# Neighborhood attention with registers, followed by a top-two mixture-of-experts feedforward

A Trainium2 kernel in raw Bass, and a series of changes to it. Each change is traced through the code, then its result is given.

The kernel runs raw engine blocks ordered only by hand-placed semaphores. A first loop over 12 bands normalises the input and projects queries, keys and values. A second phase handles 36 tiles (12 bands by 3 column tiles), each with six head pairs. It computes masked scores, softmax and values, and it runs each tile's tail (output projection, norm, transpose) inside the following tile, and its gate logits at the start of the tile after that. Bank 7 of `ps` is shared by the steps of that tail, and a later phase runs a shared expert and then 88 slots of routed experts.

## The inputs

The reference program's inputs, by name, type and shape:

~~~text
x: float32 [2, 48, 48, 192]
L0_conv_registers: float32 [16, 192]
L0_conv_qkv_w: float32 [576, 192]
L0_conv_qkv_b: float32 [576]
L0_conv_out_w: float32 [192, 192]
L0_conv_out_b: float32 [192]
L0_ffn_gate_w: float32 [16, 192]
L0_ffn_w1: float32 [16, 512, 192]
L0_ffn_w2: float32 [16, 192, 512]
L0_ffn_w3: float32 [16, 512, 192]
L0_ffn_sw1: float32 [1024, 192]
L0_ffn_sw2: float32 [192, 1024]
L0_ffn_sw3: float32 [1024, 192]
~~~

## The kernel

This version passes the check below. Parts that the changes do not touch are left out, as marked.

~~~python
import concourse.bass as bass
from concourse import mybir
from contextlib import ExitStack
def metaformer_block(nc, x, kv_reg_t, wqk, bqk, wv, bv, wo, bo, gate_t, w13a, w13b, w2, sw13, sw2,
                     ident, tri, mask_q, mask_k, token_ids, iota_e, iota_s, list_init, out):
    f32, bf16, i32 = mybir.dt.float32, mybir.dt.bfloat16, mybir.dt.int32
    ALU, ACT, AX = mybir.AluOpType, mybir.ActivationFunctionType, mybir.AxisListType
    ds = bass.ds
    D, SIDE, NB = 192, 48, 12
    BAND = 8 * SIDE
    T = NB * BAND
    NT = T // 128
    QR, QC, HALO = 8, 16, 3
    KR, KC = QR + 2 * HALO, QC + 2 * HALO
    NREG, H, E = 16, 12, 16
    NKEY = KR * KC
    CH = 110
    KW = 3 * CH
    PADT = HALO * SIDE
    KC0 = [min(max(QC * c - HALO, 0), SIDE - KC) for c in range(3)]
    EX, INTER = 16, 512
    SINTER = 1024
    SLOTS = 2 * T // 128 + EX
    V4 = 4
    XW = 256
    ctx = ExitStack()
    with ctx:
        def sem(name):
            return ctx.enter_context(nc.semaphore(name))
        def sems(name, n):
            return [sem(f"{name}{i}") for i in range(n)]
        v_dram = nc.dram_tensor("v_dram", (T + 2 * PADT, D), f32).ap()
        xn_dram = nc.dram_tensor("xn_dram", (T + 128, XW), f32).ap()
        xt_dram = nc.dram_tensor("xt_dram", (96, 2, T), f32).ap()
        acc_dram = nc.dram_tensor("acc_dram", (T + 128, D), f32).ap()
        list_dram = nc.dram_tensor("list_dram", (128 * SLOTS, 2), i32).ap()
        top = nc.sbuf_usable_end // 64 * 64 - 128
        cursor = [(nc.sbuf_base + 63) // 64 * 64]
        def place(name, shape, dt, at=None):
            size = 2 if dt == bf16 else 4
            for n in shape[1:]:
                size *= n
            size = (size + 31) // 32 * 32
            where = cursor[0] if at is None else at[0]
            t = nc.alloc_sbuf_tensor_at(name, shape, dt, offset=where)
            if at is None:
                cursor[0] += size
            else:
                at[0] += size
            return t
# ... lines 51 to 148 left out
        ps = ctx.enter_context(nc.psum_tensor("ps", [128, 8, 512], f32))
# ... lines 150 to 194 left out
        b_xTps = sem("b_xTps")
        b_xTev = sem("b_xTev")
        b_gps = sem("b_gps")
        b_lg = sem("b_lg")
        b_x2st = sems("b_x2st", 3)
        b_xn2st = sems("b_xn2st", 3)
# ... lines 201 to 237 left out
        passed_pool = sem("passed_pool")
        passed_dve = sem("passed_dve")
        pair_stage = place("pair_stage", [128, 2, 2, 2], i32, [top])
        idx_stage = place("idx_stage", [128, 2, 2], i32, [top + 64])
        def patch(dram, i, c, w):
            return dram[ds(i * BAND, BAND), :].rearrange("(r c) d -> r c d", c=SIDE)[
                :, QC * c:QC * (c + 1), 0:w]
        def head(p, hh):
            h = 2 * p + hh
            return h // 4, 32 * (h % 4)
        def back(i, c):
            return (i, c - 1) if c else (i - 1, 2)
        def back2(i, c):
            return (i, 0) if c == 2 else (i - 1, c + 1)
        block = ctx.enter_context(nc.Block())
        @block.sync
        def _(sp):
            for dst, src in ((wqk_sb, wqk), (bqk_sb, bqk), (wv_sb, wv), (bv_sb, bv), (wo_sb, wo), (bo_sb, bo),
                             (gate_sb, gate_t), (ident_sb, ident), (tri_sb, tri), (maskq_sb, mask_q),
                             (ids_sb, token_ids), (iotae_sb, iota_e), (iotas_sb, iota_s), (reg_t, kv_reg_t)):
                sp.dma_start(dst[:], src).then_inc(s_const, 16)
            sp.dma_start(list_dram.rearrange("(p s) w -> p (s w)", p=128), list_init).then_inc(l_init, 16)
            def load_band(n, u, j):
                sp.wait_ge(a_norm[u], j)
                sp.dma_start(a_x[:, u, :, :], x[ds(n * BAND, BAND), :].rearrange(
                    "(s p) d -> p s d", p=128)).then_inc(a_xld[u], 16)
            with sp.Fori(0, NB // 2) as j:
                for u in range(2):
                    load_band(2 * j + u, u, j)
            sp.wait_ge(s_zero, 1)
            sp.dma_start(v_dram[0:PADT, :].rearrange("(p a) d -> p (a d)", a=2),
                         zeros[0:PADT // 2, :]).then_inc(s_pad, 16)
            sp.dma_start(v_dram[PADT + T:2 * PADT + T, :].rearrange("(p a) d -> p (a d)", a=2),
                         zeros[0:PADT // 2, :]).then_inc(s_pad, 16)
            sp.dma_start(xn_dram[T:T + 128, :], zeros[:, 0:XW]).then_inc(s_pad, 16)
            sp.dma_start(acc_dram[T:T + 128, :], zeros[:, 0:D]).then_inc(s_pad, 16)
            sp.wait_ge(r_v, 1)
            sp.wait_ge(s_kpad, 4)
            for c in range(3):
                sp.dma_start(vst[NKEY - 2 * CH:NKEY - 2 * CH + NREG, c, 2, :], reg_v[:, :]).then_inc(r_vin, 16)
            sp.wait_ge(s_pad, 64)
            for u in range(2):
                sp.wait_ge(a_vst[u], 16 * NB // 2)
            def tile_in(i, c):
                sp.wait_ge(b_S[c][1], 3 * i)
                sp.dma_start(mst[:, c, :], mask_k[:, ds((i * 3 + c) * KW, KW)]).then_inc(b_mld[c], 16)
                sp.wait_ge(b_xb[c], i)
                sp.dma_start(x_p[:, c, :], patch(x, i, c, D)).then_inc(b_xld[c], 16)
                sp.wait_ge(b_O[c][1], 3 * i)
                keys = v_dram[ds(i * BAND, KR * SIDE), :].rearrange("(r c) d -> r c d", c=SIDE)
                for k in range(3):
                    rows = min(5, KR - 5 * k)
                    sp.dma_start(vst[0:rows * KC, c, k, :],
                                 keys[5 * k:5 * k + rows, KC0[c]:KC0[c] + KC, :]).then_inc(b_vld[c], 16)
            def tile_out(i, c):
                m = 3 * i + c
                sp.wait_ge(b_x2[c], i + 1)
                sp.dma_start(patch(acc_dram, i, c, D), x2[:, c, :]).then_inc(b_x2st[c], 16)
                sp.wait_ge(b_xn2, 2 * m + 2)
                sp.dma_start(patch(xn_dram, i, c, XW), xn2[:, c, :]).then_inc(b_xn2st[c], 16)
                sp.wait_ge(b_xTev, m + 1)
                sp.dma_start(xt_dram[:, :, ds(m * 128, 128)], xn2T[:, c, :, :]).then_inc(b_xTst[c], 16)
            sp.wait_ge(r_vin, 48)
            for c in range(3):
# ... lines 302 to 310 left out
            sp.wait_ge(b_gps, NT)
            sp.wait_ge(b_lg, NT)
            for c in range(3):
                sp.wait_ge(b_x2st[c], 16 * NB)
# ... lines 315 to 318 left out
            def c_rest(n, u, j, weights):
# ... lines 320 to 322 left out
                if weights:
                    e = 2 * n
                    sp.dma_start(w13a_sb[:, ds(e, 2), :, :], w13a[:, ds(e, 2), :, :]).then_inc(d_w, 16)
                    sp.dma_start(w13b_sb[:, ds(e, 2), :], w13b[:, ds(e, 2), :]).then_inc(d_w, 16)
                    sp.dma_start(w2_sb[:, ds(e, 2), :, :], w2[:, ds(e, 2), :, :]).then_inc(d_w, 16)
                for s in range(3):
                    w = 3 * u + s
# ... lines 330 to 334 left out
            def c_step(j, weights, more):
                for u in range(2):
                    n = 2 * j + u
                    c_rest(n, u, j, weights)
                    if more:
                        sp.dma_start(c_x[:, u, :, :],
                                     xt_dram[:, :, ds((n + 2) * BAND, BAND)]).then_inc(c_xld[u], 16)
            with sp.Fori(0, EX // 4) as j:
                c_step(j, True, True)
            c_step(4, False, True)
            c_step(5, False, False)
            for v in range(V4):
# ... lines 347 to 350 left out
        def _(pool):
# ... lines 352 to 373 left out
            def root(i, c):
                pool.wait_ge(b_var, 3 * i + c + 1)
                nc.gpsimd.tensor_tensor(b_rs[:, :], b_ve[:, :], minus_half[:, 0:1], ALU.pow).then_inc(b_pow, 1)
            def stage_tile(i, c):
                pool.wait_ge(b_S[c][1], 3 * i)
                keys = kT[:, :, ds(i * BAND, KR * SIDE)].rearrange("p g (r c) -> p g r c", c=SIDE)
                nc.gpsimd.tensor_copy(kst[:, c, :, 0:NKEY].rearrange("p g (r c) -> p g r c", c=KC),
                                      keys[:, :, :, KC0[c]:KC0[c] + KC]).then_inc(b_kq[c], 1)
                q = qT[:, :, ds(i * BAND, BAND)].rearrange("p g (r c) -> p g r c", c=SIDE)
                nc.gpsimd.tensor_copy(qst[:, c, :, :].rearrange("p g (r c) -> p g r c", c=QC),
                                      q[:, :, :, QC * c:QC * (c + 1)]).then_inc(b_kq[c], 1)
                pool.wait_ge(b_xld[c], 16 * i + 16)
                pool.wait_ge(b_x2[c], i)
                nc.gpsimd.tensor_tensor(xb[:, c, :], x_p[:, c, :], bo_sb[:, :], ALU.add).then_inc(b_xb[c], 1)
# ... lines 388 to 398 left out
            with pool.Fori(0, NT // 2) as j:
                for u in range(2):
                    n = 2 * j + u
                    pool.wait_ge(l_sc[u], 32 * j)
                    nc.gpsimd.tensor_copy(idx_stage[:, u, :], pair_idx[:, ds(n, 1), :].squeeze(1)).then_inc(l_cp, 1)
                    nc.gpsimd.tensor_copy(pair_stage[:, u, :, :].rearrange("p a b -> p (a b)"), pair_val[:, ds(n, 1), :, :].rearrange("p n a b -> p (n a b)")).then_inc(l_cp, 1)
                    pool.wait_ge(l_cp, 2 * n + 2)
                    pool.sem_inc(passed_pool, 1)
                    for k in range(2):
                        nc.gpsimd.indirect_dma_start(
                            list_dram, bass.IndirectOffsetOnAxis(ap=idx_stage[:, u, k:k + 1], axis=0),
                            pair_stage[:, u, k, :], None).then_inc(l_sc[u], 16)
            for u in range(2):
                pool.wait_ge(l_sc[u], 32 * NT // 2)
# ... lines 413 to 422 left out
            def gather(j, v, g):
                pool.wait_ge(d_sc[v], 16 * g)
                nc.gpsimd.tensor_copy(gidx[:, v, :], lists[:, ds(j, 1), 0]).then_inc(d_ix, 1)
                pool.wait_ge(d_ix, j + 1)
                pool.wait_ge(d_xTps[v % 2], 2 * g + v // 2)
                pool.sem_inc(passed_pool, 1)
                nc.gpsimd.indirect_dma_start(xg[:, v, :], None, xn_dram, bass.IndirectOffsetOnAxis(
                    ap=gidx[:, v, 0:1], axis=0)).then_inc(d_g[v], 16)
            def add_rows(j, v, g, first=False):
                pool.wait_ge(d_y, j + 1)
                if not first:
                    pool.wait_ge(d_sc[(v - 1) % V4], 16 * (g if v == 0 else g + 1))
                pool.sem_inc(passed_pool, 1)
                nc.gpsimd.indirect_dma_start(acc_dram, bass.IndirectOffsetOnAxis(
                    ap=gidx[:, v, 0:1], axis=0), ys[:, v, :], None, compute_op=ALU.add).then_inc(d_sc[v], 16)
            gather(0, 0, 0)
            gather(1, 1, 0)
            def d_step(g, first, last):
                for v in range(V4):
                    j = V4 * g + v
                    if not (last and v >= V4 - 2):
                        gather(j + 2, (v + 2) % V4, g + (v + 2) // V4)
                    if v:
                        add_rows(j - 1, v - 1, g, first and v == 1)
                    elif not first:
                        add_rows(j - 1, V4 - 1, g - 1)
            d_step(0, True, False)
            with pool.Fori(1, SLOTS // V4 - 1) as g:
                d_step(g, False, False)
            d_step(SLOTS // V4 - 1, False, True)
            add_rows(SLOTS - 1, V4 - 1, SLOTS // V4 - 1)
        @block.scalar
        def _(act):
# ... lines 456 to 460 left out
            with act.Fori(0, NB // 2) as j:
                for u in range(2):
                    act.wait_ge(a_xTps[u], j + 1)
                    nc.scalar.copy(a_xnT[:, u, :, :], ps[0:96, 0:2, 0:BAND]).then_inc(a_xnTev, 1)
                    for g in range(3):
                        w = 3 * u + g
                        act.wait_ge(a_kps[w % 2], 3 * j + w // 2 + 1)
                        nc.scalar.activation(kT[:, g, ds(PADT + (2 * j + u) * BAND, BAND)],
                                             ps[:, 4 + w % 2, 0:BAND], ACT.Identity,
                                             bias=bqk_sb[:, 3 + g:4 + g]).then_inc(a_kev[w % 2], 1)
            def probsT_odd(i, c, p):
                m = 6 * (3 * i + c) + p
                act.wait_ge(b_T[1], m + 1)
                before = back(i, c) if p < 2 else (i, c)
                if type(i) is not int or i or c or p >= 2:
                    act.wait_ge(b_O[before[1]][p % 2], 3 * before[0] + (3 if p < 2 else p // 2))
                nc.scalar.copy(probsT[0:CH, p % 2, 1, :], ps[0:CH, 5, 0:3 * 128]).then_inc(b_TevA, 1)
            def b_tile(i, c, first=False):
                n = 3 * i + c
                bi, bc = back(i, c)
                for p in range(6):
                    if p:
                        probsT_odd(i, c, p - 1)
                    elif not first:
                        probsT_odd(bi, bc, 5)
                    act.wait_ge(b_nm, 6 * n + p + 1)
                    for hh in range(2):
                        ins = nc.scalar.activation(probs[:, p % 2, hh, :], ps[:, 2 * (p % 2) + hh, 0:KW], ACT.Exp,
                                                   bias=nmax[:, p % 2, hh:hh + 1],
                                                   accum_out=sums[:, c, 2 * p + hh:2 * p + hh + 1])
                    ins.then_inc(b_exp[p % 2], 1)
                    if p == 2 and not first:
                        tail_oT(n - 1)
                    if p == 5 and not first:
                        tail_xT(bi, bc)
            def tail_oT(m):
                act.wait_ge(b_OTps, m + 1)
                act.wait_ge(b_Pps, m)
                nc.scalar.copy(oT[:, :, :].rearrange("p a b -> p (a b)"), ps[0:96, 7, 0:256]).then_inc(b_OTev, 1)
            def tail_xT(i, c):
                act.wait_ge(b_xTps, 3 * i + c + 1)
                act.wait_ge(b_xTst[c], 16 * i)
                nc.scalar.copy(xn2T[:, c, :, :].rearrange("p a b -> p (a b)"),
                               ps[0:96, 7, 0:256]).then_inc(b_xTev, 1)
            b_tile(0, 0, True)
            b_tile(0, 1)
            b_tile(0, 2)
            with act.Fori(1, NB) as i:
                for c in range(3):
                    b_tile(i, c)
            probsT_odd(NB - 1, 2, 5)
            tail_oT(NT - 1)
            tail_xT(NB - 1, 2)
            act.wait_ge(r_sub, 1)
            nc.scalar.activation(rt[1][:], rt[0][:], ACT.Exp).then_inc(r_exp, 1)
            with act.Fori(0, NB) as n:
                for m in range(8):
                    act.wait_ge(c_a[m % 2], 4 * n + m // 2 + 1)
                    act.wait_ge(c_h[m % 2], 4 * n + m // 2)
                    nc.scalar.activation(s_sg[:, m % 2, :], ps[:, m % 2, 0:BAND],
                                         ACT.Silu).then_inc(c_silu[m % 2], 1)
            def xT_split(v, g):
                q = 2 * g + v // 2
                act.wait_ge(d_xTps[v % 2], q + 1)
                act.wait_ge(d_b[v % 2], q)
                bank = 6 + v % 2
                nc.scalar.copy(xa[:, v % 2, :], ps[:, bank, 0:128]).then_inc(d_xTev[v % 2], 1)
                nc.scalar.copy(xb1[0:64, v % 2, :], ps[0:64, bank, 128:256]).then_inc(d_xTev[v % 2], 1)
                nc.scalar.copy(xb3[64:128, v % 2, :], ps[64:128, bank, 128:256]).then_inc(d_xTev[v % 2], 1)
            def d_step(g, last):
                for v in range(V4):
                    q = 2 * g + v // 2
                    act.wait_ge(d_a[v % 2], q + 1)
                    act.wait_ge(d_h[v % 2], q)
                    nc.scalar.activation(m_sg[:, v % 2, :], ps[:, v % 2, :], ACT.Silu).then_inc(d_silu[v % 2], 1)
                    if not (last and v == V4 - 1):
                        xT_split((v + 1) % V4, g + (v + 1) // V4)
            xT_split(0, 0)
            with act.Fori(0, SLOTS // V4 - 1) as g:
                d_step(g, False)
            d_step(SLOTS // V4 - 1, True)
        @block.vector
        def _(dve):
            steps = [0]
            def step(ins, base=0):
                steps[0] += 1
                ins.then_inc(dve_s, 1)
                dve.wait_ge(dve_s, base + steps[0])
# ... lines 549 to 551 left out
            A_STEPS = 2
            with dve.Fori(0, NB // 2) as j:
                for u in range(2):
# ... lines 555 to 563 left out
                    step(ins, base)
                    nc.vector.tensor_scalar(a_ve[:, :], a_mv[:, :, 1], 1e-6, None, ALU.add).then_inc(a_var, 1)
                    dve.wait_ge(a_pow, n + 1)
                    dve.wait_ge(a_xTps[u], j)
# ... lines 568 to 584 left out
            B_STEPS = 3
            def probsT_even(i, c, p):
                m = 6 * (3 * i + c) + p
                dve.wait_ge(b_T[0], m + 1)
                before = back(i, c) if p < 2 else (i, c)
                if type(i) is not int or i or c or p >= 2:
                    dve.wait_ge(b_O[before[1]][p % 2], 3 * before[0] + (3 if p < 2 else p // 2))
                nc.vector.tensor_copy(probsT[0:CH, p % 2, 0, :], ps[0:CH, 4, 0:3 * 128]).then_inc(b_TevD, 1)
            def tail_o(i, c):
                m = 3 * i + c
                steps[0] = 0
                dve.wait_ge(b_O[c][1], 3 * i + 3)
                step(nc.vector.reciprocal(rsum[:, :], sums[:, c, :]), base_b + B_STEPS * m)
                dve.wait_ge(b_OTps, m)
                nc.vector.tensor_tensor(o_n[:, :].rearrange("p (h e) -> p h e", e=16),
                                        ps[:, 6, 0:D].rearrange("p (h e) -> p h e", e=16),
                                        rsum[:, :].unsqueeze(2).broadcast_to([128, H, 16]),
                                        ALU.mult).then_inc(b_on, 1)
            def tail_x2(i, c):
# ... lines 604 to 613 left out
                step(nc.vector.bn_aggr(b_mv[:, :], b_st[:, :]), base)
                nc.vector.tensor_scalar(b_ve[:, :], b_mv[:, 1:2], 1e-5, None, ALU.add).then_inc(b_var, 1)
            def tail_norm(i, c):
                dve.wait_ge(b_pow, 3 * i + c + 1)
                dve.wait_ge(b_xn2st[c], 16 * i)
                for lo, hi, at0 in ((0, D, 0), (128, D, D)):
                    nc.vector.tensor_scalar(xn2[:, c, at0:at0 + hi - lo], x2[:, c, lo:hi], b_mv[:, 0:1],
                                            b_rs[:, 0:1], ALU.subtract, ALU.mult).then_inc(b_xn2, 1)
            def tail_logits(m):
                dve.wait_ge(b_gps, m + 1)
                nc.vector.tensor_copy(logits[:, ds(m, 1), :].squeeze(1), ps[:, 7, 0:E]).then_inc(b_lg, 1)
            def b_tile(i, c, first=False, second=False):
                n = 3 * i + c
                bi, bc = back(i, c)
                for p in range(6):
                    dve.wait_ge(b_S[c][p % 2], 3 * i + p // 2 + 1)
                    nc.vector.tensor_reduce(nmax[:, p % 2, :], ps[:, 2 * (p % 2):2 * (p % 2) + 2, 0:KW],
                                            AX.X, ALU.max, negate=True).then_inc(b_nm, 1)
                    if p:
                        probsT_even(i, c, p - 1)
                    elif not first:
                        probsT_even(bi, bc, 5)
                    if p == 1 and not first:
                        if not second:
                            tail_logits(n - 2)
                        tail_o(bi, bc)
                    if p == 4 and not first:
                        tail_x2(bi, bc)
                    if p == 5 and not first:
                        tail_norm(bi, bc)
# ... lines 644 to 654 left out
            tail_logits(NT - 1)
            dve.wait_ge(b_lg, NT)
            steps[0] = 0
            base_r = base_b + B_STEPS * NT
            def s_(ins):
                step(ins, base_r)
            def wide(a):
                return a[:, :].unsqueeze(2).broadcast_to([128, NT, E])
            def narrow(a):
                return a.unsqueeze(1).broadcast_to([128, NT, E])
# ... lines 665 to 726 left out
            s_(nc.vector.tensor_reduce(slot_f[:], slot_cmp[:], AX.X, ALU.add))
            nc.vector.tensor_scalar(slot_expert[:], slot_f[:], float(EX - 1), None, ALU.min).then_inc(r_done, 1)
            with dve.Fori(0, NB // 2) as j:
                for u in range(2):
# ... lines 731 to 744 left out
            def hT_out(v, g):
                q = 2 * g + v // 2
                dve.wait_ge(d_hTps[v % 2], q + 1)
                dve.wait_ge(d_yps[v % 2], q)
                nc.vector.tensor_copy(m_hT[:, v % 2, :], ps[:, 4, :]).then_inc(d_hTev, 1)
            def y_out(j, v, g):
                dve.wait_ge(d_yps[v % 2], 2 * g + v // 2 + 1)
                dve.wait_ge(d_sc[v], 16 * g)
                nc.vector.tensor_scalar(ys[:, v, :], ps[:, 5, 0:D], lists[:, ds(j, 1), 1].bitcast(f32), None,
                                        ALU.mult).then_inc(d_y, 1)
            def d_step(g, first):
                for v in range(V4):
# ... lines 757 to 765 left out
                    if not (first and v == 0):
                        y_out(V4 * g + v - 1, pv, pg)
            d_step(0, True)
            with dve.Fori(1, SLOTS // V4) as g:
                d_step(g, False)
            hT_out(V4 - 1, SLOTS // V4 - 1)
            y_out(SLOTS - 1, V4 - 1, SLOTS // V4 - 1)
        @block.tensor
        def _(pe):
            mm, tr = nc.tensor.matmul, nc.tensor.transpose
            pe.wait_ge(s_const, 16 * 14)
            for g in range(3):
                for c in range(2):
                    mm(ps[:, 2, NREG * g:NREG * (g + 1)], wqk_sb[:, c, 3 + g, :], reg_t[:, c, :],
                       start=c == 0, stop=c == 1)
            for c in range(2):
                ins = mm(ps[0:NREG, 3, 0:D], reg_t[:, c, :], wv_sb[:, c, :], start=c == 0, stop=c == 1)
            ins.then_inc(r_ps, 1)
            pe.wait_ge(r_k, 3)
            pe.wait_ge(r_v, 1)
            with pe.Fori(0, NB // 2) as j:
                for u in range(2):
# ... lines 788 to 790 left out
                    for c in range(2):
                        for s in range(3):
                            ins = tr(ps[0:96, c, 128 * s:128 * (s + 1)], a_xn[:, u, s, 96 * c:96 * (c + 1)],
                                     ident_sb[:, :])
                    ins.then_inc(a_xTps[u], 1)
                    pe.wait_ge(a_xnTev, n + 1)
                    for s in range(3):
                        w = 3 * u + s
                        pe.wait_ge(a_vev[w % 2], 3 * j + w // 2)
                        for c in range(2):
                            ins = mm(ps[:, 6 + w % 2, 0:D], a_xnT[:, u, c, 128 * s:128 * (s + 1)],
                                     wv_sb[:, c, :], start=c == 0, stop=c == 1)
                        ins.then_inc(a_vps[w % 2], 1)
                    for g in range(6):
                        w = 3 * u + g // 2
                        made, used, bank = ((a_qps, a_qev, 2), (a_kps, a_kev, 4))[g % 2]
                        pe.wait_ge(used[w % 2], 3 * j + w // 2)
                        for c in range(2):
                            ins = mm(ps[:, bank + w % 2, 0:BAND], wqk_sb[:, c, 3 * (g % 2) + g // 2, :],
                                     a_xnT[:, u, c, :], start=c == 0, stop=c == 1)
                        ins.then_inc(made[w % 2], 1)
            for r in range(2):
                for done in (a_qev, a_kev, a_vev):
                    pe.wait_ge(done[r], 3 * NB // 2)
            pe.wait_ge(s_kpad, 7)
            def scores(i, c, p):
                n = 3 * i + c
                if p == 0:
                    pe.wait_ge(b_kq[c], 2 * i + 2)
                    pe.wait_ge(b_mld[c], 16 * i + 16)
                pe.wait_ge(b_exp[p % 2], 3 * n + p // 2)
                for hh in range(2):
                    g, r = head(p, hh)
                    bank = 2 * (p % 2) + hh
                    mm(ps[:, bank, 0:KW], maskq_sb[r:r + 24, :], mst[r:r + 24, c, :], start=True, stop=False)
                    ins = mm(ps[:, bank, 0:KW], qst[r:r + 16, c, g, :], kst[r:r + 16, c, g, :],
                             start=False, stop=True)
                ins.then_inc(b_S[c][p % 2], 1)
            def probs_T(i, c, p):
                n = 3 * i + c
                pe.wait_ge(b_exp[p % 2], 3 * n + p // 2 + 1)
                for hh in range(2):
                    pe.wait_ge((b_TevD, b_TevA)[hh], 6 * n + p)
                    for k in range(3):
                        ins = tr(ps[0:CH, 4 + hh, 128 * k:128 * (k + 1)], probs[:, p % 2, hh, CH * k:CH * (k + 1)],
                                 ident_sb[:, :])
                    ins.then_inc(b_T[hh], 1)
            def values(i, c, p):
                n = 3 * i + c
                if p == 0:
                    pe.wait_ge(b_vld[c], 48 * i + 48)
                    pe.wait_ge(b_on, n)
                for hh in range(2):
                    pe.wait_ge((b_TevD, b_TevA)[hh], 6 * n + p + 1)
                    h = 2 * p + hh
                    for k in range(3):
                        ins = mm(ps[:, 6, 16 * h:16 * h + 16], probsT[0:CH, p % 2, hh, 128 * k:128 * (k + 1)],
                                 vst[0:CH, c, k, 16 * h:16 * h + 16], start=k == 0, stop=k == 2)
                ins.then_inc(b_O[c][p % 2], 1)
            def tail_oT(m):
                pe.wait_ge(b_on, m + 1)
                pe.wait_ge(b_lg, m)
                for c in range(2):
                    ins = tr(ps[0:96, 7, 128 * c:128 * (c + 1)], o_n[:, 96 * c:96 * (c + 1)], ident_sb[:, :])
                ins.then_inc(b_OTps, 1)
            def tail_proj(i, c):
                pe.wait_ge(b_OTev, 3 * i + c + 1)
                for c in range(2):
                    ins = mm(ps[:, 7, 0:D], oT[:, c, :], wo_sb[:, c, :], start=c == 0, stop=c == 1)
                ins.then_inc(b_Pps, 1)
            def tail_xT(i, c):
                m = 3 * i + c
                pe.wait_ge(b_xn2, 2 * m + 2)
                for k in range(2):
                    ins = tr(ps[0:96, 7, 128 * k:128 * (k + 1)], xn2[:, c, 96 * k:96 * (k + 1)], ident_sb[:, :])
                ins.then_inc(b_xTps, 1)
            def tail_gate(i, c):
                m = 3 * i + c
                pe.wait_ge(b_xTev, m + 1)
                for k in range(2):
                    ins = mm(ps[:, 7, 0:E], xn2T[:, c, k, :], gate_sb[:, k, :], start=k == 0, stop=k == 1)
                ins.then_inc(b_gps, 1)
            def b_tile(i, c, first=False, second=False):
                n = 3 * i + c
                bi, bc = back(i, c)
                for p in range(6):
                    scores(i, c, p)
                    if p:
                        probs_T(i, c, p - 1)
                    elif not first:
                        probs_T(bi, bc, 5)
                    if p > 1:
                        values(i, c, p - 2)
                    elif not first:
                        values(bi, bc, p + 4)
                    if first:
                        continue
                    if p == 0 and not second:
                        tail_gate(*back2(i, c))
                    if p == 2:
                        tail_oT(n - 1)
                    if p == 3:
                        tail_proj(bi, bc)
                    if p == 5:
                        tail_xT(bi, bc)
            b_tile(0, 0, True)
            b_tile(0, 1, False, True)
            b_tile(0, 2)
            with pe.Fori(1, NB) as i:
# ... lines 900 to 910 left out
            for k in range(2):
                for a in range(2):
                    ins = mm(ps[:, 2 * k + a, 0:NT // 2 * E], tri_sb[:, k, :],
                             rt_m[:].rearrange("p (a n) e -> p a (n e)", a=2)[:, a, :], start=True, stop=True)
            ins.then_inc(r_rank, 1)
            pe.wait_ge(r_done, 1)
            pe.wait_ge(c_w, 32)
            with pe.Fori(0, NB // 2) as j:
                for u in range(2):
                    n = 2 * j + u
                    pe.wait_ge(c_xld[u], 16 * j + 16)
                    for m in range(8):
                        for k, (used, made) in enumerate(((c_silu, c_a), (c_h, c_b))):
                            pe.wait_ge(used[m % 2], 4 * n + m // 2)
                            for c in range(2):
                                ins = mm(ps[:, 2 * k + m % 2, 0:BAND], sw13_sb[:, c, k, 128 * m:128 * (m + 1)],
                                         c_x[:, u, c, :], start=c == 0, stop=c == 1)
                            ins.then_inc(made[m % 2], 1)
# ... lines 929 to 941 left out
            def x_T(v, g):
                q = 2 * g + v // 2
                pe.wait_ge(d_g[v], 16 * g + 16)
                pe.wait_ge(d_xTev[v % 2], 3 * q)
                for k in range(2):
                    ins = tr(ps[:, 6 + v % 2, 128 * k:128 * (k + 1)], xg[:, v, 128 * k:128 * (k + 1)], ident_sb[:, :])
                ins.then_inc(d_xTps[v % 2], 1)
            def h_T(v, g):
                q = 2 * g + v // 2
                pe.wait_ge(d_h[v % 2], q + 1)
                pe.wait_ge(d_hTev, V4 * g + v)
                for k in range(4):
                    ins = tr(ps[:, 4, 128 * k:128 * (k + 1)], m_h[:, v % 2, 128 * k:128 * (k + 1)], ident_sb[:, :])
                ins.then_inc(d_hTps[v % 2], 1)
            def y_mm(j, v, g):
                e = pe.value_load(slot_expert[0:1, ds(j, 1)], min_val=0, max_val=EX - 1)
                pe.wait_ge(d_hTev, j + 1)
                pe.wait_ge(d_y, j)
                for k in range(4):
                    ins = mm(ps[:, 5, 0:D], m_hT[:, v % 2, 128 * k:128 * (k + 1)],
                             w2_sb[:].rearrange("p e k d -> p (e k d)")[:, ds(e * (4 * D) + k * D, D)],
                             start=k == 0, stop=k == 3)
                ins.then_inc(d_yps[v % 2], 1)
            def d_step(g, first, last):
                for v in range(V4):
                    j = V4 * g + v
                    q = 2 * g + v // 2
                    pv, pg = ((v - 1), g) if v else (V4 - 1, g - 1)
                    e = pe.value_load(slot_expert[0:1, ds(j, 1)], min_val=0, max_val=EX - 1)
                    wa = w13a_sb[:].rearrange("p e k d -> p (e k d)")
                    wb = w13b_sb[:].rearrange("p e d -> p (e d)")
                    pe.wait_ge(d_xTev[v % 2], 3 * q + 3)
                    for k, (half, used, made) in enumerate(((xb1, d_silu, d_a), (xb3, d_h, d_b))):
                        pe.wait_ge(used[v % 2], q)
                        mm(ps[:, 2 * k + v % 2, :], xa[:, v % 2, :], wa[:, ds(e * (2 * INTER) + k * INTER, INTER)],
                           start=True, stop=False)
                        mm(ps[:, 2 * k + v % 2, :], half[:, v % 2, :], wb[:, ds(e * INTER, INTER)],
                           start=False, stop=True).then_inc(made[v % 2], 1)
                        if k == 0:
                            if not (last and v == V4 - 1):
                                x_T((v + 1) % V4, g + (v + 1) // V4)
                            if not (first and v == 0):
                                h_T(pv, pg)
                    if not (first and v == 0):
                        y_mm(j - 1, pv, pg)
            x_T(0, 0)
            d_step(0, True, False)
            with pe.Fori(1, SLOTS // V4 - 1) as g:
                d_step(g, False, False)
            d_step(SLOTS // V4 - 1, False, True)
            h_T(V4 - 1, SLOTS // V4 - 1)
            y_mm(SLOTS - 1, V4 - 1, SLOTS // V4 - 1)
def _lay_out(x, L0_conv_registers, L0_conv_qkv_w, L0_conv_qkv_b, L0_conv_out_w, L0_conv_out_b,
             L0_ffn_gate_w, L0_ffn_w1, L0_ffn_w2, L0_ffn_w3, L0_ffn_sw1, L0_ffn_sw2, L0_ffn_sw3):
    import ml_dtypes
    import numpy as np
    def arr(a):
        return np.asarray(a)
    def halves(w):
        return np.ascontiguousarray(w.reshape(2, 96, -1).transpose(1, 0, 2))
    D, H = 192, 12
    qkv_w, qkv_b = arr(L0_conv_qkv_w), arr(L0_conv_qkv_b)
    wqk = np.zeros((D, 2, 3, 4, 32), np.float32)
    wqk[..., :16] = qkv_w[:2 * D].T.reshape(D, 2, 3, 4, 16)
    bqk = np.zeros((2, 3, 4, 32), np.float32)
    bqk[..., :16] = qkv_b[:2 * D].reshape(2, 3, 4, 16)
    o = {
        "x": arr(x).reshape(-1, D),
        "kv_reg_t": halves(arr(L0_conv_registers).T),
        "wqk": halves(wqk.reshape(D, -1)).reshape(96, 2, 6, 128),
        "bqk": np.ascontiguousarray(bqk.reshape(6, 128).T),
        "wv": halves(qkv_w[2 * D:].T),
        "bv": np.broadcast_to(qkv_b[2 * D:], (128, D)).copy(),
        "wo": halves(arr(L0_conv_out_w).T),
        "bo": np.broadcast_to(arr(L0_conv_out_b), (128, D)).copy(),
        "gate_t": halves(arr(L0_ffn_gate_w).T),
    }
    w1, w3 = (arr(w).transpose(2, 0, 1) for w in (L0_ffn_w1, L0_ffn_w3))
    o["w13a"] = np.ascontiguousarray(np.stack([w1[:128], w3[:128]], axis=2))
    o["w13b"] = np.ascontiguousarray(np.concatenate([w1[128:], w3[128:]], axis=0))
    o["w2"] = np.ascontiguousarray(arr(L0_ffn_w2).reshape(16, D, 4, 128).transpose(3, 0, 2, 1))
    o["sw13"] = np.ascontiguousarray(np.stack([halves(arr(L0_ffn_sw1).T), halves(arr(L0_ffn_sw3).T)], axis=2))
    o["sw2"] = np.ascontiguousarray(arr(L0_ffn_sw2).T.reshape(8, 128, D).transpose(1, 0, 2))
    bf = ml_dtypes.bfloat16
    o["ident"] = np.eye(128, dtype=np.float32)
    t = np.arange(128)
    o["tri"] = np.stack([t[:, None] < t[None, :], np.ones((128, 128), bool)], axis=1).astype(bf)
    mq = np.zeros((24, 128), np.float32)
    mq[t // 16, t] = 1
    mq[8 + t % 16, t] = 1
    o["mask_q"] = np.tile(np.pad(mq, ((0, 8), (0, 0))), (4, 1)).astype(bf)
    mk = np.zeros((24, 12, 3, 330), np.float32)
    for i in range(12):
        for c in range(3):
            kr0, kc0 = 8 * (i % 6) - 3, min(max(16 * c - 3, 0), 26)
            kr = kr0 + np.arange(308) // 22
            kc = kc0 + np.arange(308) % 22
            for r in range(8):
                lo = min(max(8 * (i % 6) + r - 3, 0), 41)
                mk[r, i, c, :308] = np.where((kr >= lo) & (kr < lo + 7), 0, -1e30)
            for q in range(16):
                lo = min(max(16 * c + q - 3, 0), 41)
                mk[8 + q, i, c, :308] = np.where((kc >= lo) & (kc < lo + 7), 0, -1e30)
    mk[:8, :, :, 324:] = -1e30
    o["mask_k"] = np.tile(np.pad(mk.reshape(24, -1), ((0, 8), (0, 0))), (4, 1)).astype(bf)
    n = np.arange(36)
    p = t[:, None]
    o["token_ids"] = (n // 3 * 384 + n % 3 * 16 + p // 16 * 48 + p % 16).astype(np.int32)
    o["iota_e"] = np.broadcast_to(np.arange(16, dtype=np.float32), (128, 16)).copy()
    o["iota_s"] = np.broadcast_to(np.arange(88, dtype=np.float32), (128, 88)).copy()
    li = np.zeros((128, 88, 2), np.int32)
    li[:, :, 0] = 4608 + p
    o["list_init"] = li.reshape(128, -1)
    return o
def kernel(**inputs):
    import concourse.bacc as _bacc
    from concourse import mybir as _mybir
    from concourse.bass_utils import run_bass_kernel_spmd as _run
    nc = _bacc.Bacc("TRN2", target_bir_lowering=False, num_devices=1)
    arrays, args = {}, []
    for name, a in _lay_out(**inputs).items():
        arrays[f"in_{name}"] = a
        args.append(nc.dram_tensor(f"in_{name}", a.shape, _mybir.dt.from_np(a.dtype), kind="ExternalInput").ap())
    out = nc.dram_tensor("out", (4608, 192), _mybir.dt.float32, kind="ExternalOutput").ap()
    metaformer_block(nc, *args, out)
    r = _run(nc, [arrays], core_ids=[0])
    return r.results[0]["out"].reshape(2, 48, 48, 192)
~~~

## The check

Each version is built for the chip and then run in the instruction-level simulator with its race detector on. The run must end, and the outputs must be finite and agree with the reference within bounds. A version can fail by a data race (a PSUM bank conflict among them), a semaphore race, a deadlock, NaN or inf, wrong values, a read of memory that it has not written, or a refusal by the build. The simulator fills memory that was never written with NaN and refuses most reads of bytes that still belong to an earlier tile.

## Change 1, to the kernel above

~~~diff
--- before.py
+++ after.py
@@ -501,7 +501,7 @@
                 act.wait_ge(b_xTps, 3 * i + c + 1)
                 act.wait_ge(b_xTst[c], 16 * i)
                 nc.scalar.copy(xn2T[:, c, :, :].rearrange("p a b -> p (a b)"),
-                               ps[0:96, 7, 0:256]).then_inc(b_xTev, 1)
+                               ps[0:96, 7, 256:512]).then_inc(b_xTev, 1)
             b_tile(0, 0, True)
             b_tile(0, 1)
             b_tile(0, 2)
~~~

The Scalar engine's `tail_xT` now copies columns 256 to 511 of `ps` bank 7 into `xn2T`, in place of columns 0 to 255. Two things are to be checked: whether the columns it reads hold the transposes that the Tensor engine's `tail_xT` writes before `b_xTps`, and whether `tail_gate` and the store to `xt_dram` still receive the transposed `xn2` through `xn2T`.

The Tensor engine's `tail_xT` writes `ps[0:96, 7, 128 * k:128 * (k + 1)]` for k = 0 and 1, which is columns 0 to 255, and its second transpose posts `b_xTps`. The other steps that write bank 7 in the first loop and in this phase stay in the same half: the value projection writes `0:D`, `tail_oT` columns 0 to 255, `tail_proj` `0:D` and `tail_gate` `0:E`. The copy now takes `ps[0:96, 7, 256:512]`, which has no column in common with any of them.

Take tile 0. Inside `b_tile(0, 1)` at p = 5 the Tensor engine transposes `xn2` and raises `b_xTps` to 1. The Scalar engine's wait for 1 passes, its wait on `b_xTst[0]` asks for 0, and the copy starts. The range lies inside the 512-column bank, but its contents were never written.

`tail_gate` and the store to `xt_dram` both wait on `b_xTev`, which this very copy posts, so the bad read comes before either. Through `xn2T` they would receive nothing of `xn2`; leftover PSUM contents on a chip would be just as wrong.

Verdict: it reads memory that it has not written, or goes out of bounds.

Result: the version read memory that it had not written, or went out of bounds.

~~~text
RuntimeError: Attempt to read data for psum tensor ps (id: 1) accessed memory that's uninitialized
~~~

## Change 2, to the kernel above

~~~diff
--- before.py
+++ after.py
@@ -822,7 +822,7 @@
                 for hh in range(2):
                     g, r = head(p, hh)
                     bank = 2 * (p % 2) + hh
-                    mm(ps[:, bank, 0:KW], maskq_sb[r:r + 24, :], mst[r:r + 24, c, :], start=True, stop=False)
+                    mm(ps[:, bank, 0:KW], maskq_sb[:, :], mst[:, c, :], start=True, stop=False)
                     ins = mm(ps[:, bank, 0:KW], qst[r:r + 16, c, g, :], kst[r:r + 16, c, g, :],
                              start=False, stop=True)
                 ins.then_inc(b_S[c][p % 2], 1)
@@ -849,7 +849,7 @@
                 ins.then_inc(b_O[c][p % 2], 1)
             def tail_oT(m):
                 pe.wait_ge(b_on, m + 1)
-                pe.wait_ge(b_lg, m)
+                pe.wait_ge(b_OTev, m)
                 for c in range(2):
                     ins = tr(ps[0:96, 7, 128 * c:128 * (c + 1)], o_n[:, 96 * c:96 * (c + 1)], ident_sb[:, :])
                 ins.then_inc(b_OTps, 1)
~~~

The mask matmul in `scores` now contracts over all partitions of `maskq_sb` and `mst`, and the Tensor engine's `tail_oT` waits on `b_OTev` in place of `b_lg`. Two things are to be checked: whether the full contraction still adds zero to allowed keys and a large negative to the others, and whether `tail_logits` has finished reading `ps` bank 7 before `tail_oT` overwrites it.

`mq` and `mk` have 24 rows, padded with 8 zero rows and tiled four times, so all 128 partitions of `maskq_sb` and `mst` are loaded and hold four identical copies. Each query selects one row-mask row and one column-mask row per copy. An allowed key sums eight zeros to 0. A forbidden key gets -4e30 or -8e30, far inside fp32 range, and `ACT.Exp` with the row maximum subtracted still gives 0.

`tail_oT` for each tile m but the last, whose call is among the lines left out, runs at p = 2 of `b_tile` m+1. The call before it passed `tail_proj` for tile m-1, which waits for `b_OTev` to reach m, so the new wait is already met.

The Vector engine's `b_tile` m+1 places `tail_logits(n - 2)`, tile m-1, directly before `tail_o(bi, bc)`, whose last instruction raises `b_on` to m+1. The Trainium skill (PSUM — Partial Sum Buffer) calls VectorE's queue strict FIFO, and `step` also waits for the reciprocal between them. The retained `pe.wait_ge(b_on, m + 1)` therefore puts the logits' read of bank 7 before the transposes.

Verdict: it passes the check.

Result: the version passed the check.

## Change 3, to the kernel above

~~~diff
--- before.py
+++ after.py
@@ -849,7 +849,7 @@
                 ins.then_inc(b_O[c][p % 2], 1)
             def tail_oT(m):
                 pe.wait_ge(b_on, m + 1)
-                pe.wait_ge(b_lg, m)
+                pe.wait_ge(b_OTev, m)
                 for c in range(2):
                     ins = tr(ps[0:96, 7, 128 * c:128 * (c + 1)], o_n[:, 96 * c:96 * (c + 1)], ident_sb[:, :])
                 ins.then_inc(b_OTps, 1)
~~~

The Tensor engine's `tail_oT` now waits for `b_OTev` to reach `m`, in place of `b_lg`, before transposing `o_n` into `ps` bank 7. Two things are to be checked: whether the `b_OTev` count is always reached without a circular wait, and whether the Vector engine's `tail_logits` read of bank 7 for the preceding tile is ordered before these transposes.

`b_OTev` rises once per tile, on the Scalar engine's copy of `ps[0:96, 7, 0:256]`, so m means tile m-1 is copied. The Tensor engine runs `tail_oT(n - 1)` for each tile m but the last, whose call is among the lines left out, at p = 2 of `b_tile` m+1. In the call before, at p = 3, `tail_proj` for tile m-1 waited on `3 * i + c + 1`, which equals m. The new wait is already satisfied there, and tile 0 asks for 0. The copy itself waits for `b_OTps` at m and `b_Pps` at m-1, both posted earlier, so no circle forms.

`tail_gate` for tile m-1 writes `ps[:, 7, 0:E]` at p = 0 of `b_tile` m+1. At p = 1 the Vector engine issues `tail_logits(n - 2)`, tile m-1, and then `tail_o(bi, bc)`, tile m, whose final `tensor_tensor` raises `b_on` to m+1.

By the Trainium skill (PSUM — Partial Sum Buffer) VectorE's queue is strict FIFO, and `step` holds that `tensor_tensor` behind the reciprocal. The line `pe.wait_ge(b_on, m + 1)` remains, so bank 7 has been read before the transposes overwrite it.

Verdict: it passes the check.

Result: the version passed the check.
